# A change to a kernel

A Trainium2 kernel in raw Bass. Each change is traced through the code before it is run; then its result is given, and at the end why.

## The inputs

From the reference program:

~~~python
kernel_name = 'mk_flamingo_gated_d2_seqx_r4_d26c5f'
~~~

The reference program's inputs, by name, type and shape:

~~~text
x: float32 [1, 2048, 256]
ctx_1024: float32 [1, 1601, 256]
mask_BxS2_bk0: bool [1, 1601]
g_xattn: float32 [2]
g_ffn: float32 [2]
L0_xattn_g1: float32 [256]
L0_xattn_b1: float32 [256]
L0_xattn_g2: float32 [256]
L0_xattn_b2: float32 [256]
L0_xattn_Wq: float32 [256, 1024]
L0_xattn_Wkv: float32 [256, 2048]
L0_xattn_Wout: float32 [1024, 256]
L0_ffn_router_w: float32 [256, 8]
L0_ffn_router_b: float32 [8]
L0_ffn_W1: float32 [8, 256, 128]
L0_ffn_b1: float32 [8, 128]
L0_ffn_W2: float32 [8, 128, 256]
L0_ffn_b2: float32 [8, 256]
L1_xattn_Wq: float32 [256, 256]
L1_xattn_bq: float32 [256]
L1_xattn_Wk: float32 [256, 256]
L1_xattn_bk: float32 [256]
L1_xattn_Wv: float32 [256, 256]
L1_xattn_bv: float32 [256]
L1_xattn_Wo: float32 [256, 256]
L1_xattn_bo: float32 [256]
L1_ffn_w_gate: float32 [1024, 256]
L1_ffn_w_up: float32 [1024, 256]
L1_ffn_w_down: float32 [256, 1024]
~~~

## The kernel

This version passes the check below. Parts that the changes do not touch are left out, as marked.

~~~python
import concourse.bass as bass
from concourse import mybir
from contextlib import ExitStack
FP32 = mybir.dt.float32
FP16 = mybir.dt.float16
BF16 = mybir.dt.bfloat16
ALU = mybir.AluOpType
ACT = mybir.ActivationFunctionType
AX = mybir.AxisListType
P = 128
D = 256
DC = D // P
# ... lines 13 to 18 left out
QB = 512
NU = TOK // QB
HALF = P // 2
EPS = 1e-5
WSCALE = 16.0
# ... lines 24 to 50 left out
def allocate(nc, ctx):
    m = Memory()
    def sb(name, shape, dt=FP32):
        return ctx.enter_context(nc.sbuf_tensor(name, shape, dt))
# ... lines 55 to 60 left out
    m.tg = sb("tanh_gates", [P, 4])
    m.slot = [ctx.enter_context(nc.psum_tensor(f"slot{n}", [P, 1024], FP32)) for n in range(2)]
    m.bank = [ctx.enter_context(nc.psum_tensor(f"bank{n}", [P, 512], FP32)) for n in range(2)]
    m.wide = ctx.enter_context(nc.psum_tensor("wide", [P, 1024], FP32))
    return m
def stage_setup(nc, m, x_in, gates_in, rows, ctx_in):
    with Semaphores(nc, "setup") as sem, ExitStack() as ctx:
# ... lines 68 to 91 left out
        def _(act):
            act.wait_ge(gates_sem, 16)
            nc.scalar.activation(m.tg[:, :], gates[:, :], ACT.Tanh)
def stage_norm(nc, m, tag, src, nt, hi=None, lo=None, norms=1, affine=None, rows=None, ahead_of_use=(), context=None):
    groups = [list(range(a, min(a + 4, nt))) for a in range(0, nt, 4)] if rows is None else []
    with Semaphores(nc, tag) as sem, ExitStack() as ctx:
        def sb(name, shape, dt=FP32):
            return ctx.enter_context(nc.sbuf_tensor(f"{tag}_{name}", shape, dt))
# ... lines 100 to 139 left out
        def _(dve):
# ... lines 141 to 147 left out
            nc.vector.reciprocal(rstd[:, :], std[:, :]).then_inc(rstd_done, 1)
            dve.wait_ge(rstd_done, 1)
            dve.wait_ge(aggregated, nt)
            if norms == 2:
                nc.vector.tensor_tensor(var2[:, :], mv[:, :, 1], rstd[:, :], ALU.mult).then_inc(rstd_done, 1)
                dve.wait_ge(rstd_done, 2)
                nc.vector.tensor_tensor(var2[:, :], var2[:, :], rstd[:, :], ALU.mult).then_inc(var2_done, 1)
                dve.wait_ge(std_done, 2)
                nc.vector.reciprocal(var2[:, :], std[:, :]).then_inc(rstd_done, 1)
                dve.wait_ge(rstd_done, 3)
                nc.vector.tensor_tensor(rstd[:, :], rstd[:, :], var2[:, :], ALU.mult).then_inc(rstd_done, 1)
                dve.wait_ge(rstd_done, 4)
            for t in range(nt):
                nc.vector.tensor_scalar(xn[:, t, :], src[:, t, :], mv[:, t, 0:1], rstd[:, t:t + 1],
                                        ALU.subtract, ALU.mult).then_inc(normed, 1)
# ... lines 163 to 171 left out
        def _(act):
# ... lines 173 to 180 left out
            for g, tiles in enumerate(groups):
                w = len(tiles) * P
                for c in range(DC):
                    n = g * DC + c
                    act.wait_ge(turned, n + 1)
                    if affine is None:
                        nc.scalar.activation(hi[:, c, g * 512:g * 512 + w], m.slot[n % 2][:, 0:w], ACT.Copy).then_inc(hi_done, 1)
# ... lines 188 to 190 left out
                    nc.scalar.activation(y[:, n % 2, 0:w], m.slot[n % 2][:, 0:w], ACT.Identity,
                                         bias=gb[:, 1, c:c + 1], scale=gb[:, 0, c:c + 1]).then_inc(y_ready, 1)
                    act.wait_ge(y_ready, n + 1)
                    nc.scalar.activation(hi[:, c, g * 512:g * 512 + w], y[:, n % 2, 0:w], ACT.Copy).then_inc(hi_done, 1)
# ... lines 195 to 206 left out
class Latent:
    def __init__(self):
# ... lines 209 to 211 left out
        self.q_scale, self.gate = 0.125, 0
        self.ring = 6
        self.units = self.groups * NU
        self.steps = self.units * self.nt
        self.blocks = QB // P
        self.full = 7
        self.lead = self.nt + 4
        self.kchunks = [(a, 512) for a in range(0, NX * P, 512)] + [(NX * P + a, min(512, CTXP - a)) for a in range(0, CTXP, 512)]
        self.nx = NX * P // 512
        self.tail_at, self.tail = 1536, CTX - 1536
        self.vgroups = [list(range(a, min(a + 4, self.nt))) for a in range(0, self.nt, 4)]
# ... lines 223 to 231 stand in the diff
    NT, NL, R, S = a.nt, a.nl, a.ring, a.steps
    assert a.nkq == 12 and a.nv == 8 and len(a.turns) == a.kq_turns + a.v_turns
    with Semaphores(nc, "a0") as sem, ExitStack() as ctx:
        def sb(name, shape, dt=FP32):
            return ctx.enter_context(nc.sbuf_tensor(f"a0_{name}", shape, dt))
        w_st = sb("w_staged", [P, 3 * DC * P])
        w_hi, w_lo = sb("w_hi", [P, 3 * DC * P], FP16), sb("w_lo", [P, 3 * DC * P], FP16)
        w16, wscale = sb("w_scaled", [P, 3 * DC * P]), sb("w_scale", [P, 1])
        wo = [sb(f"wo{n}", [P, D]) for n in range(2)]
        kh = [sb(f"k_hi{n}", [P, a.keys], FP16) for n in range(2)]
        kl = [sb(f"k_lo{n}", [P, a.keys], FP16) for n in range(2)]
        qh = [sb(f"q_hi{n}", [P, TOK], FP16) for n in range(2)]
        ql = [sb(f"q_lo{n}", [P, TOK], FP16) for n in range(2)]
        val = [sb(f"val{n}", [P, NT, P]) for n in range(2)]
        prob = sb("prob", [P, R, 2 * QB])
        acc_v, acc_p = sb("acc_v", [P, 2, 2 * QB]), sb("acc_p", [P, 2, 2 * QB])
        shift = [sb(f"shift{n}", [P, a.blocks, P], FP16) for n in range(2)]
        ones16, ones = sb("ones16", [P, P], FP16), sb("ones", [P, HALF])
# ... lines 250 to 256 stand in the diff
        mbias = sb("mask_bias", [P, NT])
        pairs = m.wide[:, :].rearrange("p (h n) -> p h n", h=2)
        av, side = m.bank
        w_loaded, w_scaled, w_split, wo_loaded = sem("w_loaded"), sem("w_scaled"), sem("w_split"), sem("wo_loaded")
        wscale_set, mask_loaded, zeroed, prep = sem("wscale_set"), sem("mask_loaded"), sem("zeroed"), sem("prep")
        proj_done, hi_done, lo_done = sem("proj_done"), sem("hi_done"), sem("lo_done")
        masks_ready, zeroed_rows, replaced, v_done = sem("masks_ready"), sem("zeroed_rows"), sem("replaced"), sem("v_done")
        scores_ready, probs_ready, av_done = sem("scores_ready"), sem("probs_ready"), sem("av_done")
        max_ready, max_used = sem("max_ready"), sem("max_used")
# ... lines 266 to 272 stand in the diff
            return a.turns.index((u, t)) if (u, t) in a.turns else None
        def kq(g, c):
            return 12 * g + c + 1
        def vals(g, v):
            return 8 * g + v + 1
        order = [("proj", 0, i) for i in range(a.kq_turns + a.v_turns)]
        for w in range(a.units):
            for t in range(NT):
                order.append(("scores", w, t))
                i = proj_turn(w % NU, t)
                if i is not None and w // NU + 1 < a.groups:
                    order.append(("proj", w // NU + 1, i))
# ... lines 285 to 292 left out
        def half(what, z):
            return m.slot[slot_of[what]][:, z * QB:(z + 1) * QB]
        def key_chunk(c):
            return c if c < a.nx else c - NU if c >= a.nx + NU else None
        def chunk(g, c):
            n = key_chunk(c)
            if n is not None:
                at, w = a.kchunks[n]
                return kh[g % 2][:, at:at + w], kl[g % 2][:, at:at + w], w
            at = (c - a.nx) * QB
            return qh[g % 2][:, at:at + QB], ql[g % 2][:, at:at + QB], QB
        @block.sync
        def _(sp):
# ... lines 306 to 309 left out
            for g in range(1, a.groups):
                sp.wait_ge(w_split, g)
                sp.dma_start(w_st[:, :], w_in[g, :, :]).then_inc(w_loaded, 16)
                if g >= 2:
                    sp.wait_ge(out_ready, 2 * NU * (g - 1))
# ... lines 315 to 317 left out
        def _(pool):
            def split(g):
                scale = wscale[:, 0:1].broadcast_to([P, 3 * DC * P])
# ... lines 321 to 323 left out
                nc.gpsimd.tensor_tensor(w_hi[:, :], w_st[:, :], scale, ALU.mult)
                nc.gpsimd.tensor_tensor(w16[:, :], w_st[:, :], scale, ALU.mult).then_inc(w_scaled, 1)
                pool.wait_ge(w_scaled, g + 1)
                nc.gpsimd.tensor_tensor(w_lo[:, :], w16[:, :], w_hi[:, :], ALU.subtract).then_inc(w_split, 1)
            def add(w, t):
# ... lines 329 to 332 left out
                    pool.wait_ge(den_ready, w - 1)
                pool.wait_ge(probs_ready, k + 1)
                acc = acc_p[:, w % 2, :]
                before = acc
                if n == 0:
                    before = prob[:, (w * NT + a.pool_tiles[0]) % R, :]
                else:
                    pool.wait_ge(added_p, adds_p * w + n)
                nc.gpsimd.tensor_tensor(acc, before, prob[:, k % R, :], ALU.add).then_inc(added_p, 1)
            def add_up(w):
                pool.wait_ge(added_v, adds_v * (w + 1))
# ... lines 344 to 361 stand in the diff
            nc.gpsimd.memset(neg_max[:, :, :], 0.0)
            nc.gpsimd.memset(ones16[:, :], 1.0)
            nc.gpsimd.memset(ones[:, :], 1.0).then_inc(zeroed, 1)
            for w in range(a.units):
                g, u = divmod(w, NU)
                for t in range(NT):
                    if u == 0 and t == 4 and g + 1 < a.groups:
# ... lines 369 to 385 stand in the diff
                what = ("proj", g, i)
                for z in range(2):
                    act.wait_ge(proj_done, 20 * g + 2 * i + z + 1)
                    if i < a.kq_turns:
                        c = 2 * i + z
                        hi, _, w = chunk(g, c)
                        scale = (a.q_scale if key_chunk(c) is None else 1.0) / WSCALE
                        nc.scalar.activation(hi, half(what, z)[:, 0:w], ACT.Copy, scale=scale).then_inc(hi_done, 1)
                    else:
                        tiles = a.vgroups[2 * (i - a.kq_turns) + z]
                        dst = val[g % 2][:, tiles[0]:tiles[-1] + 1, :].rearrange("p t c -> p (t c)")
                        nc.scalar.activation(dst, half(what, z)[:, 0:len(tiles) * P], ACT.Copy, scale=1.0 / WSCALE).then_inc(v_done, 1)
            def take_raw(w):
                act.wait_ge(av_done, (w + 1) * NT)
# ... lines 400 to 410 stand in the diff
                if k >= R:
                    act.wait_ge(av_done, k - R + 1)
                    v, s = divmod(k - R, NT)
                    if s in a.pool_tiles:
                        act.wait_ge(added_p, adds_p * v + max(a.pool_tiles.index(s), 1))
                    else:
                        act.wait_ge(added_v, adds_v * v + max(a.dve_tiles.index(s), 1))
                slot = m.slot[slot_of["scores", w, t]]
                nc.scalar.activation(prob[:, k % R, :], slot[:, :], ACT.Exp, bias=mbias[:, t:t + 1]).then_inc(probs_ready, 1)
            for i in range(a.kq_turns + a.v_turns):
                project(0, i)
            act.wait_ge(prep, 1)
            for w in range(a.units):
                g, u = divmod(w, NU)
# ... lines 425 to 440 stand in the diff
                what = ("proj", g, i)
                for z in range(2):
                    c = 2 * i + z
                    hi, lo, w = chunk(g, c)
                    scale = (a.q_scale if key_chunk(c) is None else 1.0) / WSCALE
                    dve.wait_ge(hi_done, kq(g, c))
                    nc.vector.scalar_tensor_tensor(lo, half(what, z)[:, 0:w], scale, hi, ALU.mult, ALU.subtract).then_inc(lo_done, 1)
            def pair(n):
                w, i = divmod(n, NT)
                dve.wait_ge(max_ready, n + 1)
                if i == 0 and w >= 2:
# ... lines 452 to 465 left out
            def shift_of(w):
                dve.wait_ge(turned, w + 1)
                rows = side[:, 0:P].rearrange("p (o q) -> p o q", o=1).broadcast_to([P, a.blocks, P])
                mine = pick[:, :].rearrange("p (j o) -> p j o", o=1).broadcast_to([P, a.blocks, P])
                nc.vector.tensor_tensor(shift[w % 2][:, :, :], rows, mine, ALU.mult).then_inc(shift_ready, 1)
            def add(w, t):
                n, k = a.dve_tiles.index(t) - 1, w * NT + t
                if n < 0:
                    return
                if n == 0 and w >= 2:
                    dve.wait_ge(total_ready, w - 1)
                dve.wait_ge(probs_ready, k + 1)
                acc = acc_v[:, w % 2, :]
                before = acc
                if n == 0:
                    before = prob[:, (w * NT + a.dve_tiles[0]) % R, :]
                else:
                    dve.wait_ge(added_v, adds_v * w + n)
                nc.vector.tensor_tensor(acc, before, prob[:, k % R, :], ALU.add).then_inc(added_v, 1)
# ... lines 485 to 496 stand in the diff
            dve.wait_ge(masks_ready, 1)
            parts = [(x, ct, c) for x, ct in ((m.xh, m.ch), (m.xl, m.cl)) for c in range(DC)]
            for x, ct, c in parts:
                nc.vector.tensor_tensor(ct[:, c, :], ct[:, c, :], valid[:, :], ALU.mult).then_inc(zeroed_rows, 1)
            for n, (x, ct, c) in enumerate(parts):
                dve.wait_ge(zeroed_rows, n + 1)
                nc.vector.scalar_tensor_tensor(ct[:, c, :], hidden[:, :], x[:, c, 0:1], ct[:, c, :], ALU.mult, ALU.add).then_inc(replaced, 1)
            nc.vector.memset(mbias[:, 0:NL], 0.0)
            nc.vector.tensor_tensor(pick[:, :], m.ident[:, 0:a.blocks], m.ident[:, HALF:HALF + a.blocks], ALU.add)
            nc.vector.tensor_scalar(mbias[:, NL:NT], mcol_u8[:, :], -1.0, -MASKED, ALU.add, ALU.mult).then_inc(prep, 1)
            dve.wait_ge(prep, 1)
# ... lines 508 to 511 left out
                if n == NT - 1:
                    max_of(0)
            shift_of(0)
            for w in range(a.units):
                g, u = divmod(w, NU)
                for t in range(NT):
                    n = w * NT + t + a.lead
                    if n < S:
                        pair(n)
                    if t == a.last_pair and w + 1 < a.units:
                        max_of(w + 1)
                    if t == a.turn_at and w + 1 < a.units:
# ... lines 524 to 529 stand in the diff
                        add(w - 1, t + NT - 2)
                    i = proj_turn(u, t)
                    if i is not None and i < a.kq_turns and g + 1 < a.groups:
                        project(g + 1, i)
            for t in range(NT, NT + 2):
                if t - 2 in a.dve_tiles:
# ... lines 536 to 541 stand in the diff
                at = (what * DC + c) * P
                return part[:, at:at + P]
            def free_slot(what):
                n = order.index(what) if what[0] == "proj" else place[what]
                if n >= 2:
                    pe.wait_ge(*freed(n - 2))
            def project(g, i):
                what = ("proj", g, i)
                free_slot(what)
                pe.wait_ge(w_split, g + 1)
                for z in range(2):
                    out = half(what, z)
                    if i < a.kq_turns:
                        c = 2 * i + z
                        key = key_chunk(c) is not None
                        at, w = a.kchunks[key_chunk(c)] if key else ((c - a.nx) * QB, QB)
                        tokens = at < NL * P
# ... lines 559 to 561 left out
                        at -= 0 if tokens else NL * P
                        for q, (wt, lo) in enumerate([(w_hi, 0), (w_hi, 1), (w_lo, 0)]):
                            for d in range(DC):
                                ins = nc.tensor.matmul(out[:, 0:w], weights(wt, 1 if key else 0, d), src[lo][:, d, at:at + w],
                                                       start=(q == 0 and d == 0), stop=(q == 2 and d == DC - 1))
                    else:
                        for b, t in enumerate(a.vgroups[2 * (i - a.kq_turns) + z]):
                            src = (m.xh, m.xl) if t < NL else (m.ch, m.cl)
                            at = (t if t < NL else t - NL) * P
                            for q, (wt, lo) in enumerate([(w_hi, 0), (w_hi, 1), (w_lo, 0)]):
                                for d in range(DC):
                                    ins = nc.tensor.matmul(out[:, b * P:(b + 1) * P], src[lo][:, d, at:at + P], weights(wt, 2, d),
                                                           start=(q == 0 and d == 0), stop=(q == 2 and d == DC - 1))
                    ins.then_inc(proj_done, 1)
            def pair(n):
# ... lines 577 to 583 left out
                for j in blocks:
                    q0 = u * QB + j * P
# ... lines 586 to 594 left out
            def scores(w, t):
# ... lines 596 to 603 left out
                ks, qs = slice(t * P, (t + 1) * P), slice(u * QB, (u + 1) * QB)
# ... lines 605 to 613 left out
            def values(w, t):
                g, u = divmod(w, NU)
                k = w * NT + t
                if t == 0:
                    if u == 0:
                        pe.wait_ge(v_done, vals(g, a.nv - 1))
                    if w:
                        pe.wait_ge(raw_ready, w)
                pe.wait_ge(probs_ready, k + 1)
                for h in range(2):
                    r = slice(h * HALF, (h + 1) * HALF)
                    ins = nc.tensor.matmul(av[r, :], val[g % 2][:, t, r], prob[:, k % R, h * QB:(h + 1) * QB],
                                           start=(t == 0), stop=(t == NT - 1), tile_position=(0, h * HALF))
# ... lines 627 to 632 stand in the diff
                ins.then_inc(den_ready, 1)
            def outputs(w, z):
                g = w // NU
                if z == 0:
# ... lines 637 to 643 stand in the diff
                ins.then_inc(out_ready, 1)
# ... lines 645 to 651 stand in the diff
                project(0, i)
            for n in range(a.lead):
                if n == NT:
                    turn(0)
                pair(n)
                if n % 6 == 5 and n // 6 < a.v_turns:
                    project(0, a.kq_turns + n // 6)
            pe.wait_ge(prep, 1)
            for w in range(a.units):
                g, u = divmod(w, NU)
                for t in range(NT):
# ... lines 663 to 677 left out
                    if w and t == a.sums_at:
                        sums(w - 1)
                    for z in range(2):
                        if w and t == a.out_at[z]:
                            outputs(w - 1, z)
                    if t == a.turn_at and w + 1 < a.units:
# ... lines 684 to 687 left out
            last = a.units - 1
# ... lines 689 to 693 left out
class Attention:
    def __init__(self, name, latents, head, heads, q_scale, biased, gate):
# ... lines 696 to 704 left out
        self.gate = gate
# ... lines 706 to 713 left out
        self.nblock = QB // self.qblock
# ... lines 715 to 721 left out
        self.dve_tiles = [t for t in range(self.nt) if t not in self.pool_tiles] if not self.stacked else []
        if self.stacked:
            self.raw_at, self.den_after, self.pieces, self.att_at, self.out_after = 3, 4, 4, 9, 12
        else:
            self.raw_at, self.den_after, self.pieces, self.att_at, self.out_after = 2, 4, 2, 8, 12
        self.turn_after, self.res_at = 2, self.out_after + 2
        assert NU == 4 and AHEAD == 2
def stage_attention(nc, m, a, w_in, wo_in, mask_in, bv_in=None, bo_in=None, ahead_of_use=()):
    NT, NL, KEYS = a.nt, a.nl, a.keys
    NK, NV = len(a.kchunks), len(a.vgroups)
# ... lines 732 to 738 left out
    with Semaphores(nc, a.name) as sem, ExitStack() as ctx:
        def sb(name, shape, dt=FP32):
            return ctx.enter_context(nc.sbuf_tensor(f"{a.name}_{name}", shape, dt))
# ... lines 742 to 746 left out
        def weights(half, what, c):
            at = (what * DC + c) * P
            return half[:, at:at + P]
# ... lines 750 to 761 left out
        prob = sb("prob", [P, RP, 2 * QB])
        if not a.stacked:
            acc_v, acc_p = sb("acc_v", [P, 2, 2 * QB]), sb("acc_p", [P, 2, 2 * QB])
# ... lines 765 to 767 left out
        rden = sb("rden", [P, QB])
        att = sb("att", [P, QB])
        gated = sb("gated", [P, 2 * QB])
# ... lines 771 to 792 left out
        raw_ready = sem("raw_ready")
        den_ready, inverted = sem("den_ready"), sem("inverted")
        att_ready, out_ready = sem("att_ready"), sem("out_ready")
        gated_ready, res_added = sem("gated_ready"), sem("res_added")
# ... lines 797 to 820 left out
        for u in range(NU):
            for t, z in sorted(room[u]):
                for _ in range(room[u][t, z]):
                    n = len(banks[u])
                    used = banks[u][-1] if n else 1
                    banks[u].append((used + 1) % (3 if t > a.den_after + a.pieces else 2) if used < 2 else 0)
# ... lines 827 to 829 left out
        def consumed(k, i):
# ... lines 831 to 833 left out
            return gated_ready, place(i, u)
# ... lines 835 to 841 left out
        def _(sp):
# ... lines 843 to 851 left out
            def lay_q(u, i):
                wait(sp, scores_ready, i * STEPS + (u + 1) * NS if i is not None else 0)
                c = slice(u * QB, (u + 1) * QB)
# ... lines 855 to 865 left out
            def lay_shift(i, u):
                sp.wait_ge(shift_ready, i * NU + u + 1)
                for h in range(G):
                    dst = q_op[h][-1][HALF:HALF + 1, u * QB:(u + 1) * QB].rearrange("o (j q) -> o j q", q=QW)
# ... lines 870 to 885 left out
            def group(i, last=False):
# ... lines 887 to 891 left out
                sp.wait_ge(out_ready, place(i, 0))
# ... lines 893 to 921 left out
        def _(pool):
            def split(n):
                scale = wscale[:, 0:1].broadcast_to([P, 3 * DC * P])
                pool.wait_ge(w_loaded, n * 16 + 16)
                nc.gpsimd.tensor_tensor(w_hi[:, :], w_st[:, 0:3 * DC * P], scale, ALU.mult)
                if a.biased:
                    nc.gpsimd.tensor_tensor(qk_bias[:, :], w_st[:, 3 * DC * P:], bscale[:, :], ALU.mult)
                nc.gpsimd.tensor_tensor(w16[:, :], w_st[:, 0:3 * DC * P], scale, ALU.mult).then_inc(split16, 1)
                pool.wait_ge(split16, n + 1)
                nc.gpsimd.tensor_tensor(w_lo[:, :], w16[:, :], w_hi[:, :], ALU.subtract).then_inc(w_split, 1)
            def divide(i, u):
                pool.wait_ge(raw_ready, place(i, u))
                pool.wait_ge(inverted, place(i, u))
                nc.gpsimd.tensor_tensor(att[:, :], att[:, :], rden[:, :], ALU.mult).then_inc(att_ready, 1)
            def residual(i, u):
                pool.wait_ge(gated_ready, place(i, u))
                pool.wait_ge(res_added, place(i, u))
                o = (u - 1) % NU
                xs = m.x[:, 4 * o:4 * o + 4, :].rearrange("p t d -> p (t d)")
                nc.gpsimd.tensor_tensor(xs, gated[:, :], xs, ALU.add).then_inc(res_added, 1)
            def add_up(i, u):
                pool.wait_ge(added_v, summed(a.dve_tiles, i, u, 0))
                pool.wait_ge(added_p, summed(a.pool_tiles, i, u, 0))
                acc = acc_p[:, (u - 1) % 2, :]
                nc.gpsimd.tensor_tensor(acc, acc, acc_v[:, (u - 1) % 2, :], ALU.add).then_inc(total_ready, 1)
            def add(i, u, t):
# ... lines 948 to 958 left out
                nc.gpsimd.tensor_tensor(acc_p[:, u % 2, :], before, prob[:, k % RP, :], ALU.add).then_inc(added_p, 1)
            def group(i, last=False):
                for u in range(NU):
                    for t in range(NS):
# ... lines 963 to 967 left out
                        if t == a.att_at:
                            divide(i, u)
                        if t == a.res_at:
                            residual(i, u)
                        if t in a.pool_tiles:
                            add(i, u, t)
# ... lines 974 to 991 left out
            if a.biased:
                for t in range(NX):
                    nc.gpsimd.tensor_tensor(m.x[:, t, :], m.x[:, t, :], bos[:, :], ALU.add)
            nc.gpsimd.memset(gated[:, 0:1], 0.0).then_inc(res_added, 1)
# ... lines 996 to 1000 left out
            divide(a.groups, 0)
            residual(a.groups, 0)
        @block.scalar
        def _(act):
            def project_values(it):
                g0, y0 = groups_before(it), y_before(it)
                for n, tiles in enumerate(a.vgroups):
# ... lines 1008 to 1010 left out
                    if a.biased:
                        act.wait_ge(y_used, y0 + n - RY + 1)
                        nc.scalar.activation(y[:, n % RY, 0:w], src, ACT.Copy, scale=1.0 / WSCALE).then_inc(proj_read, 1)
                    else:
                        dst = val[:, tiles[0]:tiles[-1] + 1, :].rearrange("p t c -> p (t c)")
                        nc.scalar.activation(dst, src, ACT.Copy, scale=1.0 / WSCALE).then_inc(proj_read, 1)
            def project_next(it, n0):
# ... lines 1018 to 1020 left out
                for j in range(NKQ):
                    n, b = n0 + j, (yn + j) % RY
                    c0, w = a.kchunks[j][:2] if j < NK else ((j - NK) * QB, QB)
# ... lines 1024 to 1029 left out
                    scale = (1.0 if j < NK else a.q_scale) / WSCALE
                    if a.biased:
                        bias = qk_bias[:, 1:2] if j < NK else qk_bias[:, 0:1]
                        nc.scalar.activation(y[:, b, 0:w], src, ACT.Identity, bias=bias, scale=scale)
                        nc.scalar.activation(hi, src, ACT.Identity, bias=bias, scale=scale).then_inc(proj_read, 1)
                    else:
                        nc.scalar.activation(y[:, b, 0:w], src, ACT.Copy, scale=scale)
                        nc.scalar.activation(hi, src, ACT.Copy, scale=scale).then_inc(proj_read, 1)
            def take_raw(i, u):
                act.wait_ge(av_done, (i * NU + u) * NT + 1)
                nc.scalar.activation(att[:, :], m.bank[(u - 1) % 2][:, :], ACT.Copy).then_inc(raw_ready, 1)
            def gate_outputs(i, u, slot):
                act.wait_ge(out_ready, place(i, u))
                nc.scalar.activation(gated[:, :], m.slot[slot][:, :], ACT.Copy, scale=m.tg[:, a.gate:a.gate + 1]).then_inc(gated_ready, 1)
            def group(i, last=False):
                project_values(i + 1)
                if not a.stacked:
                    act.wait_ge(added_p, summed(a.pool_tiles, i, 0, 0))
                    act.wait_ge(added_v, summed(a.dve_tiles, i, 0, 0))
                for u in range(NU):
                    if u == NEXT_AT and not last:
                        project_next(i + 1, NV)
                    for t in range(NS):
# ... lines 1053 to 1058 left out
                        if k >= RP:
                            o = (k - RP) // PAIRS
                            act.wait_ge(av_done, i * TILES + o + 2)
                            for tiles, added in ((a.pool_tiles, added_p), (a.dve_tiles, added_v)):
# ... lines 1063 to 1076 left out
        def _(dve):
# ... lines 1078 to 1095 left out
            link(nc.vector.tensor_scalar(mbias[:, NL:NT], mcol_u8[:, :], -1.0, -MASKED, ALU.add, ALU.mult))
            if a.biased:
# ... lines 1098 to 1100 left out
                link(nc.vector.tensor_scalar(bos[:, :], bo[:, :], m.tg[:, a.gate:a.gate + 1], None, ALU.mult))
            nc.vector.memset(rden[:, 0:1], 0.0).then_inc(prep, 1)
            nc.vector.memset(rden[:, 1:2], 0.0).then_inc(av_done, 1)
            nc.vector.memset(rden[:, 2:3], 0.0).then_inc(added_p, 1)
            nc.vector.memset(rden[:, 3:4], 0.0).then_inc(added_v, 1)
            def project_values(it, group):
                g0 = groups_before(it)
                for n, tiles in enumerate(a.vgroups if a.biased else []):
# ... lines 1109 to 1111 left out
                    nc.vector.tensor_tensor(val[:, tiles[0]:tiles[-1] + 1, :],
                                            y[:, n % RY, 0:w * P].rearrange("p (t c) -> p t c", c=P),
                                            row.broadcast_to([P, w, P]), ALU.add).then_inc(y_used, 1)
            def project_next(it, n0):
                g0, yn = groups_before(it), n0 if a.biased else 0
                for j in range(NKQ):
                    key = j < NK
                    c0, w = a.kchunks[j][:2] if key else ((j - NK) * QB, QB)
# ... lines 1120 to 1123 left out
                    if key and not a.kchunks[j][2]:
                        b0 = c0 - NL * P
                        km = kmask[:, b0:b0 + w]
                        nc.vector.scalar_tensor_tensor(km, hi[:, c0:c0 + w], k0, valid[:, b0:b0 + w],
                                                       ALU.subtract, ALU.mult).then_inc(kmask_part, 1)
                        dve.wait_ge(kmask_part, it * (NK - NL // 4) + (j - NL // 4) + 1)
                        nc.vector.tensor_scalar(km, km, k0, None, ALU.add)
# ... lines 1131 to 1151 left out
            def add(i, u, t):
                if t not in a.dve_tiles[1:]:
                    return
                n, k = a.dve_tiles.index(t) - 1, u * NT + t
# ... lines 1156 to 1158 left out
                if n == 0:
                    before = prob[:, (u * NT + a.dve_tiles[0]) % RP, :]
                else:
                    before = acc_v[:, u % 2, :]
                    dve.wait_ge(added_v, summed(a.dve_tiles, i, u, n))
                nc.vector.tensor_tensor(acc_v[:, u % 2, :], before, prob[:, k % RP, :], ALU.add).then_inc(added_v, 1)
            def invert(i, u, piece):
                if piece == 0:
                    dve.wait_ge(den_ready, place(i, u))
                c = slice(piece * QB // a.pieces, (piece + 1) * QB // a.pieces)
                ins = nc.vector.reciprocal(rden[:, c], m.bank[(u - 1) % 2][:, c])
                if piece == a.pieces - 1:
                    ins.then_inc(inverted, 1)
            def group(i, last=False):
                project_values(i + 1, i)
                for u in range(NU):
# ... lines 1175 to 1178 left out
                    for t in range(NS):
                        if 0 <= t - a.den_after - 1 < a.pieces:
# ... lines 1181 to 1186 left out
                        if not a.stacked:
                            if t:
                                add(i, u, t - 1)
                            elif u:
                                add(i, u - 1, NT - 1)
                    if finding:
                        max_of_unit(ahead(i, u))
                if not a.stacked:
                    add(i, NU - 1, NT - 1)
# ... lines 1196 to 1207 left out
            for piece in range(a.pieces):
                invert(a.groups, 0, piece)
        @block.tensor
        def _(pe):
# ... lines 1212 to 1224 left out
            def project_next(it, n0):
                g0 = groups_before(it)
                wait(pe, w_split, 1 if n0 == 0 else 0)
                for j in range(NKQ):
                    n, key = n0 + j, j < NK
                    c0, w, tokens = a.kchunks[j] if key else ((j - NK) * QB, QB, True)
# ... lines 1231 to 1248 left out
            def wide_free(unit, bank):
                if max_before[bank] is None and bank == 2:
                    pe.wait_ge(inverted, unit - AHEAD + 1)
# ... lines 1252 to 1267 left out
            def scores(i, u, s, k, groups, beside):
# ... lines 1269 to 1276 left out
                for z in range(2):
                    h = first_head + z
                    for n in range(n_pass):
                        ins = nc.tensor.matmul(m.slot[k % 2][:, z * QB:(z + 1) * QB], k_op[h][n][:, t * P:(t + 1) * P],
                                               q_op[h][n][:, u * QB:(u + 1) * QB], start=(n == 0), stop=(n == n_pass - 1))
# ... lines 1282 to 1284 left out
            def values(i, u, t, groups):
# ... lines 1286 to 1292 left out
                for h in range(G):
                    r = slice(h * PITCH, (h + 1) * PITCH)
                    ins = nc.tensor.matmul(m.bank[u % 2][r, :], val[:, t, r], prob[:, (k + h // 2) % RP, h % 2 * QB:(h % 2 + 1) * QB],
                                           start=(t == 0), stop=(t == NT - 1), tile_position=(0, h * PITCH))
                ins.then_inc(av_done, 1)
            def sums(i, u):
                pe.wait_ge(raw_ready, place(i, u))
                if a.stacked:
                    nc.tensor.matmul(m.bank[(u - 1) % 2][:, :], spread[:, :], att[:, :], start=True, stop=True).then_inc(den_ready, 1)
                    return
                pe.wait_ge(total_ready, place(i, u))
                for h in range(2):
                    ins = nc.tensor.matmul(m.bank[(u - 1) % 2][h * HALF:(h + 1) * HALF, :], ones[:, :],
                                           acc_p[:, (u - 1) % 2, h * QB:(h + 1) * QB], start=True, stop=True)
                ins.then_inc(den_ready, 1)
            def outputs(i, u, slot):
                if u == 1:
                    pe.wait_ge(wo_loaded, i * 16 + 16)
                pe.wait_ge(att_ready, place(i, u))
                for j in range(QB // P):
                    ins = nc.tensor.matmul(m.slot[slot][:, j * D:(j + 1) * D], att[:, j * P:(j + 1) * P], wo[:, :], start=True, stop=True)
                ins.then_inc(out_ready, 1)
# ... lines 1315 to 1365 left out
    def sb(name, shape):
        return ctx.enter_context(nc.sbuf_tensor(f"moe_{name}", shape, FP32))
# ... lines 1368 to 1373 left out
def stage_experts(nc, m, gate, weights):
    NB = TOK // QB
    STEPS = NB * NE
    with Semaphores(nc, "moe") as sem, ExitStack() as ctx:
        def sb(name, shape, dt=FP32):
            return ctx.enter_context(nc.sbuf_tensor(f"moe_{name}", shape, dt))
# ... lines 1380 to 1390 left out
        h = sb("hidden", [P, 2, QB])
        y, y_h, y_l = sb("y", [P, 2, QB]), sb("y_hi", [P, 2, QB], FP16), sb("y_lo", [P, 2, QB], FP16)
# ... lines 1393 to 1414 left out
        def _(act):
            for n, (w, hi, lo, s) in enumerate(splits):
                nc.scalar.activation(flat(w), flat(w), ACT.Copy, scale=s).then_inc(w_hi_done, 1)
                act.wait_ge(w_hi_done, 2 * n + 1)
                nc.scalar.activation(flat(hi), flat(w), ACT.Copy).then_inc(w_hi_done, 1)
            act.wait_ge(shifted, 1)
            nc.scalar.activation(flat(lg), flat(lg), ACT.Exp).then_inc(exp_done, 1)
            for g in range(NB):
                act.wait_ge(wt_turned, g + 1)
                nc.scalar.activation(wt_h[:, g * QB:(g + 1) * QB], sbank(g), ACT.Copy).then_inc(wt_read, 1)
            for n in range(STEPS):
# ... lines 1426 to 1429 left out
                nc.scalar.activation(h[:, n % 2, :], hbank(n), ACT.Gelu, bias=b1[:, e:e + 1], scale=1.0 / WSCALE).then_inc(h_done, 1)
# ... lines 1431 to 1433 left out
                nc.scalar.activation(y_h[:, n % 2, :], y[:, n % 2, :], ACT.Copy).then_inc(yh_done, 1)
        @block.vector
        def _(dve):
# ... lines 1437 to 1444 left out
            link(nc.vector.tensor_scalar(tgs[:, :], m.tg[:, gate:gate + 1], 1.0 / WSCALE, None, ALU.mult))
# ... lines 1446 to 1448 left out
            link(nc.vector.scalar_tensor_tensor(lg[:, :, :], logits, 1.0 / WSCALE, rbb, ALU.mult, ALU.add))
# ... lines 1450 to 1454 left out
            link(nc.vector.reciprocal(total[:, :], total[:, :]))
            link(nc.vector.tensor_tensor(lg[:, :, :], lg[:, :, :], col(total), ALU.mult))
# ... lines 1457 to 1459 left out
            link(nc.vector.tensor_tensor(pair_sum[:, :], top[:, :, 0], top[:, :, 1], ALU.add))
            link(nc.vector.reciprocal(pair_sum[:, :], pair_sum[:, :]))
# ... lines 1462 to 1466 left out
            link(nc.vector.tensor_tensor(left[:, :, :], left[:, :, :], lg[:, :, :], ALU.mult))
            nc.vector.tensor_tensor(wt[:, :, 0:NE], left[:, :, :], col(pair_sum), ALU.mult).then_inc(weights_done, 1)
            for g in range(NB):
                dve.wait_ge(wt_read, g + 1)
                nc.vector.tensor_tensor(wt_l[:, g * QB:(g + 1) * QB], sbank(g), wt_h[:, g * QB:(g + 1) * QB],
                                        ALU.subtract).then_inc(wt_ready, 1)
            def residual(b):
                dve.wait_ge(step_used, (b + 1) * NE)
                for z in range(2):
                    xs = m.x[:, 4 * b + 2 * z:4 * b + 2 * z + 2, :].rearrange("p t d -> p (t d)")
                    ins = nc.vector.scalar_tensor_tensor(xs, obank(b, z), tgs[:, 0:1], xs, ALU.mult, ALU.add)
                ins.then_inc(out_used, 1)
            for n in range(STEPS):
# ... lines 1480 to 1482 left out
                nc.vector.tensor_tensor(y[:, n % 2, :], sbank(n), h[:, n % 2, :], ALU.mult).then_inc(y_done, 1)
                dve.wait_ge(yh_done, n + 1)
                nc.vector.tensor_tensor(y_l[:, n % 2, :], y[:, n % 2, :], y_h[:, n % 2, :], ALU.subtract).then_inc(yl_done, 1)
                if b and e == 1:
                    residual(b - 1)
            residual(NB - 1)
        @block.tensor
        def _(pe):
# ... lines 1491 to 1499 left out
            def first(n):
# ... lines 1501 to 1507 left out
                for wv, half in ((w1_h, m.xh), (w1_h, m.xl), (w1_l, m.xh)):
                    for c in range(DC):
                        ins = nc.tensor.matmul(hbank(n), wv[:, c, e, :], half[:, c, b * QB:(b + 1) * QB], start=(q == 0), stop=(q == 5))
                        q += 1
                ins.then_inc(h_ready, 1)
            def spread(n):
# ... lines 1514 to 1516 left out
                for q, half in enumerate((wt_h, wt_l)):
                    ins = nc.tensor.matmul(sbank(n), pick[:, e, :], half[:, b * QB:(b + 1) * QB], start=(q == 0), stop=(q == 1))
                ins.then_inc(spread_ready, 1)
            def second(n):
                b, e = divmod(n, NE)
                if e == 0:
                    if b >= 2:
                        pe.wait_ge(out_used, b - 1)
                    for j in range(4):
                        for q, (half, bv) in enumerate(((wt_h, b2_h), (wt_h, b2_l), (wt_l, b2_h))):
                            nc.tensor.matmul(obank(b, j // 2)[:, (j % 2) * D:(j % 2 + 1) * D],
                                             half[:, b * QB + j * P:b * QB + (j + 1) * P], bv[:, :],
# ... lines 1529 to 1553 left out
def stage_quantised(nc, m, xn, gate, wf, out):
    KF = FF // P
    with Semaphores(nc, "ffn") as sem, ExitStack() as ctx:
        def sb(name, shape, dt=FP32):
            return ctx.enter_context(nc.sbuf_tensor(f"ffn_{name}", shape, dt))
# ... lines 1559 to 1584 left out
        def _(dve):
# ... lines 1586 to 1591 left out
            for n in range(3):
                ins = nc.vector.tensor_reduce(wsum[:, n:n + 1], wf[n][:, :], AX.X, ALU.add, apply_absolute_value=True)
# ... lines 1594 to 1598 left out
            link(nc.vector.reciprocal(ascale[:, :], amax[:, :]))
            nc.vector.tensor_scalar(ascale[:, :], ascale[:, :], 127.0, None, ALU.mult)
            link(nc.vector.tensor_scalar(adq[:, :], amax[:, :], 1.0 / 127.0, None, ALU.mult))
            dve.wait_ge(wmean_done, 1)
            link(nc.vector.tensor_scalar(wmean[:, :], m.bank[0][:, 0:3], 1.0 / (FF * D), 1e-5, ALU.mult, ALU.max))
            link(nc.vector.reciprocal(wscale[:, :], wmean[:, :]))
            nc.vector.tensor_scalar(gs[:, :], adq[:, :], wmean[:, 0:1], None, ALU.mult)
            nc.vector.tensor_scalar(gain[:, :], wmean[:, 2:3], m.tg[:, gate:gate + 1], None, ALU.mult)
            nc.vector.tensor_scalar(us[:, :], adq[:, :], wmean[:, 1:2], None, ALU.mult).then_inc(scales_ready, 1)
            for n in range(3):
                link(nc.vector.tensor_scalar(wf[n][:, :], wf[n][:, :], wscale[:, n:n + 1], ROUND, ALU.mult, ALU.add))
# ... lines 1610 to 1614 left out
            def residual(t):
                dve.wait_ge(down_ready, t + 1)
                nc.vector.scalar_tensor_tensor(m.x[:, t, :], m.bank[1][:, 0:D], hdq[:, t % 2:t % 2 + 1], m.x[:, t, :], ALU.mult, ALU.add).then_inc(x_done, 1)
            take_x(0)
            take_x(1)
            for t in range(NX):
                dve.wait_ge(up_ready, t + 1)
                dve.wait_ge(silu_done, t + 1)
                nc.vector.scalar_tensor_tensor(hh[:, t % 2, :], m.slot[1][:, :], us[:, t:t + 1], sg[:, t % 2, :],
                                               ALU.mult, ALU.mult).then_inc(h_done, 1)
# ... lines 1625 to 1627 left out
                link(nc.vector.tensor_scalar(mx, mx, 1e-5, 1.0 / 127.0, ALU.max, ALU.mult))
                link(nc.vector.reciprocal(hscale[:, t % 2:t % 2 + 1], mx))
                link(nc.vector.tensor_scalar(hh[:, t % 2, :], hh[:, t % 2, :], hscale[:, t % 2:t % 2 + 1], ROUND, ALU.mult, ALU.add))
                nc.vector.tensor_scalar(hh[:, t % 2, :], hh[:, t % 2, :], ROUND, 127.0, ALU.subtract, ALU.min).then_inc(hi_ready, 1)
                link(nc.vector.tensor_scalar(hdq[:, t % 2:t % 2 + 1], mx, gain[:, :], None, ALU.mult))
                if t:
                    residual(t - 1)
                if t + 2 < NX:
                    take_x(t + 2)
            residual(NX - 1)
        @block.gpsimd
        def _(pool):
            pool.wait_ge(scales_ready, 1)
            for t in range(NX):
                if t >= 2:
                    pool.wait_ge(xt_turned, t - 1)
                nc.gpsimd.tensor_scalar(xi[:, t % 2, :], xn[:, t, :], ascale[:, t:t + 1], ROUND, ALU.mult, ALU.add).then_inc(xi_part, 1)
                pool.wait_ge(xi_part, t + 1)
                nc.gpsimd.tensor_scalar(xi[:, t % 2, :], xi[:, t % 2, :], ROUND, 127.0, ALU.subtract, ALU.min).then_inc(xi_ready, 1)
        def take_h(t, act):
# ... lines 1648 to 1650 left out
            nc.scalar.activation(ht[:, t % 2, :, :].rearrange("p k q -> p (k q)"), m.wide[:, :], ACT.Copy).then_inc(ht_ready, 1)
        @block.scalar
        def _(act):
            act.wait_ge(scales_ready, 1)
            for t in range(NX):
# ... lines 1656 to 1658 left out
                nc.scalar.activation(sg[:, t % 2, :], m.slot[0][:, :], ACT.Silu, scale=gs[:, t:t + 1]).then_inc(silu_done, 1)
# ... lines 1660 to 1802 left out
~~~

## The check

Each version is built for the chip and then run in the instruction-level simulator with its race detector on. The run must end, and the outputs must be finite and agree with the reference within bounds. A version can fail by a data race, a semaphore race, a deadlock, NaN or inf, wrong values, a read of memory that it has not written, or a refusal by the build. The simulator fills memory that was never written with NaN and refuses most reads of bytes that still belong to an earlier tile.

## Change 1, to the kernel above

~~~diff
--- before.py
+++ after.py
@@ -223,9 +223,9 @@
         self.nk, self.nkq, self.nv = len(self.kchunks), len(self.kchunks) + NU, len(self.vgroups)
         self.kq_turns, self.v_turns = self.nkq // 2, self.nv // 2
         self.turns = [(0, 11), (0, 21), (1, 11), (1, 21), (2, 5), (2, 11), (2, 21), (3, 5), (3, 11), (3, 21)]
-        self.sums_at, self.invert_at, self.pieces, self.divide_at, self.out_at = 9, 10, 4, 14, (17, 19)
+        self.sums_at, self.invert_at, self.pieces, self.divide_at, self.out_at = 9, 12, 4, 16, (17, 19)
         self.last_pair, self.turn_at = 24, 25
-        self.dve_tiles = [2, 7, 12, 17, 22, 27]
+        self.dve_tiles = [5, 7, 9, 15, 17]
         self.pool_tiles = [t for t in range(self.nt) if t not in self.dve_tiles]
 def stage_latent(nc, m, w_in, wo_in, mask_in):
     a = Latent()
@@ -250,7 +250,7 @@
         pick = sb("pick", [P, a.blocks])
         part_max = sb("part_max", [P, 2, 2, a.blocks, a.full + 1])
         neg_max = sb("neg_max", [P, 2, HALF])
-        rden, att, gated = sb("rden", [P, QB]), sb("att", [P, QB]), sb("gated", [P, 2, QB])
+        att = sb("att", [P, QB])
         valid_u8 = sb("valid_u8", [P, CTXP], mybir.dt.uint8)
         valid, hidden = sb("valid", [P, CTXP], FP16), sb("hidden", [P, CTXP], FP16)
         mcol_u8 = sb("mcol_u8", [P, NCT], mybir.dt.uint8)
@@ -266,7 +266,7 @@
         neg_ready, turned, shift_ready = sem("neg_ready"), sem("turned"), sem("shift_ready")
         added_v, added_p, total_ready = sem("added_v"), sem("added_p"), sem("total_ready")
         raw_ready, den_ready, inverted = sem("raw_ready"), sem("den_ready"), sem("inverted")
-        att_ready, out_ready, gated_ready, res_added = sem("att_ready"), sem("out_ready"), sem("gated_ready"), sem("res_added")
+        att_ready, out_ready, res_added = sem("att_ready"), sem("out_ready"), sem("res_added")
         block = ctx.enter_context(nc.Block())
         adds_v, adds_p = len(a.dve_tiles) - 1, len(a.pool_tiles) - 1
         def proj_turn(u, t):
@@ -344,18 +344,6 @@
                 pool.wait_ge(added_p, adds_p * (w + 1))
                 acc = acc_p[:, w % 2, :]
                 nc.gpsimd.tensor_tensor(acc, acc, acc_v[:, w % 2, :], ALU.add).then_inc(total_ready, 1)
-            def divide(w):
-                pool.wait_ge(raw_ready, w + 1)
-                pool.wait_ge(inverted, w + 1)
-                nc.gpsimd.tensor_tensor(att[:, :], att[:, :], rden[:, :], ALU.mult).then_inc(att_ready, 1)
-            def residual(w, z):
-                n = 2 * w + z
-                pool.wait_ge(gated_ready, n + 1)
-                if n:
-                    pool.wait_ge(res_added, n)
-                at = 4 * (w % NU) + 2 * z
-                xs = m.x[:, at:at + 2, :].rearrange("p t d -> p (t d)")
-                nc.gpsimd.tensor_tensor(xs, gated[:, z, :], xs, ALU.add).then_inc(res_added, 1)
             nc.gpsimd.memset(wscale[:, :], WSCALE).then_inc(wscale_set, 1)
             pool.wait_ge(wscale_set, 1)
             split(0)
@@ -369,17 +357,9 @@
                         split(g + 1)
                     if w and t == 2:
                         add_up(w - 1)
-                    if w and t == a.divide_at:
-                        divide(w - 1)
-                    for z in range(2):
-                        if w and t == a.out_at[z] + 2:
-                            residual(w - 1, z)
                     if t in a.pool_tiles:
                         add(w, t)
             add_up(a.units - 1)
-            divide(a.units - 1)
-            residual(a.units - 1, 0)
-            residual(a.units - 1, 1)
         @block.scalar
         def _(act):
             def project(g, i):
@@ -400,11 +380,6 @@
                 if w:
                     act.wait_ge(out_ready, 2 * w)
                 nc.scalar.activation(att[:, :], av[:, :], ACT.Copy).then_inc(raw_ready, 1)
-            def gate_half(w, z):
-                act.wait_ge(out_ready, 2 * w + z + 1)
-                if w:
-                    act.wait_ge(res_added, 2 * w + z - 1)
-                nc.scalar.activation(gated[:, z, :], side[:, :], ACT.Copy, scale=m.tg[:, a.gate:a.gate + 1]).then_inc(gated_ready, 1)
             def weigh(w, t):
                 k = w * NT + t
                 act.wait_ge(scores_ready, k + 1)
@@ -425,16 +400,11 @@
                 for t in range(NT):
                     if w and t == 2:
                         take_raw(w - 1)
-                    for z in range(2):
-                        if w and t == a.out_at[z] + 1:
-                            gate_half(w - 1, z)
                     weigh(w, t)
                     i = proj_turn(u, t)
                     if i is not None and g + 1 < a.groups:
                         project(g + 1, i)
             take_raw(a.units - 1)
-            gate_half(a.units - 1, 0)
-            gate_half(a.units - 1, 1)
         @block.vector
         def _(dve):
             def project(g, i):
@@ -485,12 +455,19 @@
             def invert(w, piece):
                 if piece == 0:
                     dve.wait_ge(den_ready, w + 1)
-                    if w:
-                        dve.wait_ge(att_ready, w)
                 c = slice(piece * QB // a.pieces, (piece + 1) * QB // a.pieces)
-                ins = nc.vector.reciprocal(rden[:, c], side[:, c])
-                if piece == a.pieces - 1:
-                    ins.then_inc(inverted, 1)
+                nc.vector.reciprocal(side[:, c], side[:, c]).then_inc(inverted, 1)
+            def divide(w):
+                dve.wait_ge(raw_ready, w + 1)
+                dve.wait_ge(inverted, a.pieces * (w + 1))
+                nc.vector.tensor_tensor(att[:, :], att[:, :], side[:, :], ALU.mult).then_inc(att_ready, 1)
+            def residual(w, z):
+                dve.wait_ge(out_ready, 2 * w + z + 1)
+                if w >= NU:
+                    dve.wait_ge(res_added, 2 * (w - NU) + z + 1)
+                at = 4 * (w % NU) + 2 * z
+                xs = m.x[:, at:at + 2, :].rearrange("p t d -> p (t d)")
+                nc.vector.scalar_tensor_tensor(xs, side[:, :], m.tg[:, a.gate:a.gate + 1], xs, ALU.mult, ALU.add).then_inc(res_added, 1)
             dve.wait_ge(mask_loaded, 32)
             nc.vector.tensor_copy(valid[:, :], valid_u8[:, :])
             nc.vector.tensor_scalar(hidden[:, :], valid_u8[:, :], -1.0, 1.0, ALU.mult, ALU.add).then_inc(masks_ready, 1)
@@ -524,6 +501,11 @@
                         shift_of(w + 1)
                     if w and 0 <= t - a.invert_at < a.pieces:
                         invert(w - 1, t - a.invert_at)
+                    if w and t == a.divide_at:
+                        divide(w - 1)
+                    for z in range(2):
+                        if w and t == a.out_at[z] + 1:
+                            residual(w - 1, z)
                     if t - 2 in a.dve_tiles:
                         add(w, t - 2)
                     elif w and t + NT - 2 in a.dve_tiles:
@@ -536,6 +518,9 @@
                     add(a.units - 1, t - 2)
             for piece in range(a.pieces):
                 invert(a.units - 1, piece)
+            divide(a.units - 1)
+            residual(a.units - 1, 0)
+            residual(a.units - 1, 1)
         @block.tensor
         def _(pe):
             def weights(part, what, c):
@@ -627,6 +612,8 @@
                 ins.then_inc(av_done, 1)
             def sums(w):
                 pe.wait_ge(total_ready, w + 1)
+                if w:
+                    pe.wait_ge(res_added, 2 * w)
                 for h in range(2):
                     ins = nc.tensor.matmul(side[h * HALF:(h + 1) * HALF, :], ones[:, :], acc_p[:, w % 2, h * QB:(h + 1) * QB],
                                            start=True, stop=True, tile_position=(0, h * HALF))
@@ -637,7 +624,7 @@
                     pe.wait_ge(att_ready, w + 1)
                     pe.wait_ge(wo_loaded, 16 * (g + 1))
                 else:
-                    pe.wait_ge(gated_ready, 2 * w + 1)
+                    pe.wait_ge(res_added, 2 * w + 1)
                 for b in range(2):
                     j = 2 * z + b
                     ins = nc.tensor.matmul(side[:, b * D:(b + 1) * D], att[:, j * P:(j + 1) * P], wo[g % 2][:, :], start=True, stop=True)
@@ -645,7 +632,7 @@
             def turn(w):
                 pe.wait_ge(neg_ready, w + 1)
                 if w >= 2:
-                    pe.wait_ge(gated_ready, 2 * (w - 1))
+                    pe.wait_ge(res_added, 2 * (w - 1))
                 nc.tensor.transpose(side[:, 0:P], neg_max[:, :, :].rearrange("p h c -> p (h c)"), m.ident[:, :]).then_inc(turned, 1)
             place = {what: n for n, what in enumerate(order)}
             for i in range(a.kq_turns):
~~~

### Trace

1. The diff, in order.
 - Constants: `invert_at` 10→12, `divide_at` 14→16, `dve_tiles` becomes `[5, 7, 9, 15, 17]`; `pool_tiles` is the complement.
 - Buffers: `rden` and `gated` go; `att` stays. Semaphore `gated_ready` goes.
 - Pool: `divide` and `residual` removed, loop and tail.
 - ACT: `gate_half` removed, loop and tail.
 - DVE: `invert` works in place on PSUM `side`, one `inverted` per piece; new `divide` (`att`, `side`) and `residual` (`m.x`, `side`, `m.tg`), calls at t=16, 18, 20 and in the tail.
 - PE: `sums` gains a `res_added` wait; `outputs` z=1 and `turn` move from `gated_ready` to `res_added`.

2. Are the counts consistent? `adds_v` = 4, with `adds_p` following from the complement. DVE `add(w, t - 2)` runs at t=7 (index 0, returns), 9, 11, 17, 19, giving four increments. The tail and the wrap branch `t + NT - 2 in a.dve_tiles` never fire: `a.nv == 8` in groups of four puts NT at 29 or more, so t+NT-2 is at least 27. `add_up(w)` waits `adds_v * (w + 1)` = 4, 8, and so on. The sums agree.

3. Can the six-slot `prob` ring be overwritten early? DVE's first pair is tiles 5 and 7; tile 5 stays live until tile 7 is added. `weigh(w, 11)` reuses slot 5 and waits `adds_v * v + max(0, 1)`, the first add, issued at DVE t=9. `weigh(13)` waits 1, `weigh(15)` waits 2 (tile 9), `weigh(21)` waits 3 (tile 15), `weigh(23)` waits 4 (tile 17). Pool's first pair is 0 and 1, guarded in the same way by `added_p`. Each reuse is behind its reader's count.

4. Does `acc_v` survive? Its first write for w≥2 waits `total_ready` ≥ w-1, which means `add_up(w-2)` has completed. Later adds wait `adds_v * w + n`. `add_up(w)` needs all four. This holds at w=2 (`total_ready` 1) and at the last unit.

5. Operand legality. `reciprocal(side, side)` is fp32 in PSUM on the Vector engine, one tensor input, with 4-byte writes. `divide` takes `att` from SBUF and `side` from PSUM. `residual` takes `side` from PSUM, `xs` from SBUF, and a [P, 1] scalar. The Trainium skill's PSUM page allows at most one tensor input from PSUM and 4-byte PSUM writes; all three comply. Shapes: `side` is [P, 512], `xs` is two tiles of 256 = 512, `att` is 512. `m.tg` was written by the setup stage.

6. In-place `side` within a unit. `sums(w)` writes both halves and increments `den_ready` on the last matmul; matmuls complete in order. DVE piece 0 waits `den_ready` ≥ w+1; pieces 1 to 3 follow on the same engine over disjoint 128-column ranges. `divide(w)` waits `inverted` ≥ 4(w+1): 4 for w=0, 8 for w=1. The read-after-write on DVE is therefore covered by a semaphore, which matters because the skill says queue order alone is not enough there. `att_ready` then increments.

7. `outputs(w, 0)` waits `att_ready` ≥ w+1, so the divide has finished reading `side` and writing `att`. `residual(w, 0)` waits `out_ready` ≥ 2w+1. `outputs(w, 1)` waits `res_added` ≥ 2w+1, exactly that residual. `residual(w, 1)` waits 2w+2. For w=0 the values are `out_ready` 1, `res_added` 1, `out_ready` 2, `res_added` 2. For w=5: 11, 11, 12, 12. No PE write overlaps a DVE read of the bank. `start=True` clears the written bits, so DVE's PSUM writes leave nothing to accumulate onto.

8. Does `turn(w + 1)` at t=25 overwrite live outputs? It waits `res_added` ≥ 2w, the total after `residual(w-1, 1)`. At w=1, `turn(2)` waits 2. `turn(1)` runs before any `sums`. Against `shift_of(0)`: `turn(1)` waits `neg_ready` 2; the incrementing line is in omitted code, but the call `max_of(1)` follows `shift_of(0)` on DVE.

9. Does `sums(w)` overwrite the `side` columns that `shift_of(w + 1)` reads? The old last DVE add was tile 27, issued after `shift_of` at t=25, so `added_v` then `total_ready` also ordered this. Now tile 17 is added at t=19, before `shift_of`, and that chain is lost. The new wait, `res_added` ≥ 2w, is met at DVE t=20, also before t=25, so it does not restore it. The remaining order is `shift_ready`: `scores(w+1, t)` consumes `shift[(w+1) % 2]`, and PE must wait for it before unit w+1, well before `sums(w)` at t=9 of that unit. The wait is in omitted lines 596 to 603; those lines are unchanged, and DVE writes `shift` in the same instruction that reads `side`. Without such a wait the scores themselves would already race on `shift`. For the last unit `turn` has no successor, and the new wait covers `residual(last-1, 1)`, which protects the tail `sums`.

10. `att` across units. `take_raw(w)` on ACT waits `out_ready` ≥ 2w, when both `outputs(w-1, z)` have read `att`, and these came after `att_ready` w. `divide(w)` waits `raw_ready` ≥ w+1. No unordered pair remains. Dropping `att_ready` from `invert` goes with `rden`.

11. `m.x`: each slice is revisited after NU=4 units. `residual(4, 0)` waits `res_added` ≥ 1, `residual(4, 1)` waits 2; the previous writer's number is 2(w-4)+z+1. Slices within one pass are disjoint. All `res_added` increments come from DVE, which is strict FIFO, so no increment from another engine can meet a wait. `inverted` and `att_ready` also have a single source.

12. Deadlock inside a unit? DVE t=12 waits for PE `sums(w-1)` at t=9, which needs `total_ready` w. Pool gives that at t=2 after `added_v` 4w, complete at DVE t=19 of unit w-1. PE `outputs` z=0 at t=17 needs DVE t=16; DVE t=18 needs PE t=17; PE t=19 needs DVE t=18; DVE t=20 needs PE t=19. Every edge points to a smaller t. `divide` at t=16 needs `take_raw(w-1)` at ACT t=2, which needs `out_ready` 2(w-1) from PE t=19 of unit w-1.

13. Ring waits against the new DVE blocking. While DVE waits at t=12 it has issued the add of tile 9 (t=11), so ACT can go to `weigh(20)` as far as DVE tiles matter. While it waits at t=18, tile 15 is added, so ACT reaches `weigh(22)`; PE at t=17 needs scores only a few tiles ahead. DVE projection turns at 5, 11 and 21 wait for ACT work after `weigh(5)`, `weigh(11)` and `weigh(21)`; the last two need DVE adds at t=9 and t=17, both earlier. The exact PE lead is in omitted lines 663 to 677, but the margin is several tiles.

14. Tail: DVE performs four inverts, then `divide`, then two residuals. PE's tail calls are left out; `sums(last)` needs `add_up(last)` and `res_added` 2·last, reached at DVE t=20 of the last unit. No printed line still names `rden`, `gated` or `gated_ready` in this stage. SBUF use falls.

15. Weighing. No fault emerges. The riskiest new situation is `sums` writing `side` after `shift_of` with the `added_v` chain gone; it closes through the wait that scores must have on `shift_ready`, which is not printed. The riskiest new access, the in-place reciprocal in PSUM, is closed by `dve.wait_ge(inverted, a.pieces * (w + 1))` and `pe.wait_ge(att_ready, w + 1)`. The forecast is a pass.

Verdict before the run: it passes the check (chance of passing: 87 in 100).

### Result

The version passed the check. It also gave the right result on a Trainium2 chip.

## Why change 1 passed

A near version failed with a data race:

~~~text
PsumBankConflict: PSUM bank conflict (core 0): PE WRITE(bank1) and the earlier DVE READ(bank1) both use PSUM bank 5, partitions 0-31, and nothing orders them: the earlier instruction is DVE instruction #1557 and engine PE is only synchronized with DVE instructions through #1556.
[cut]
~~~

From that version to this one:

~~~diff
--- before.py
+++ after.py
@@ -613,4 +613,6 @@
             def sums(w):
                 pe.wait_ge(total_ready, w + 1)
+                if w:
+                    pe.wait_ge(res_added, 2 * w)
                 for h in range(2):
                     ins = nc.tensor.matmul(side[h * HALF:(h + 1) * HALF, :], ones[:, :], acc_p[:, w % 2, h * QB:(h + 1) * QB],
~~~

The weakest place is `side` (`m.bank[1]`) in the last unit. `residual(w - 1, 1)` reads it at DVE t=20. The last DVE add is now tile 17, at t=19, so `total_ready` proves DVE progress only up to that add. In earlier units `turn(w + 1)` at t=25 waits `res_added` ≥ 2w before the next `sums(w)`. The last unit has no such turn. There only the new `pe.wait_ge(res_added, 2 * w)` in `sums` orders the final matmuls after that residual.

The near version lacks exactly this wait. Its message names a PE write and an earlier DVE read of bank1, with PE synchronized through #1556 and the read at #1557. That fits the tile-17 add followed by the residual; likely, as the message names neither function. In the last unit no `pair`, `turn` or projection falls between those two.

The deciding rule is in the Trainium skill's PSUM page: two engines on one bank and quadrant need a semaphore. Within a unit, `den_ready`, `out_ready`, `res_added` and `att_ready` give that order.

The trace in hindsight. The forecast was right. Step 9 decided it with its last sentence: the new wait covers `residual(last-1, 1)` before the tail `sums`, where `turn` has no successor. The near version's message supports this. Step 15 ranks the `shift_of` read as riskiest instead, but names its closing line honestly as unprinted.

The counts recompute: `adds_v` 4, ring waits 1, 1, 2, 3, 4, `res_added` 11 and 12 at w=5, and 2·last at t=20.

Steps 8, 9, 13 and 14 rest partly on left-out lines: the `neg_ready` increment, the `shift_ready` wait in scores, the PE lead and the tail calls. The pass settles those doubts for the checker, and the chip run gave the right result.

To carry over. When a change moves PSUM reads to another engine and shortens that engine's accumulation list, check in the last unit what the old completion count still covers, since a guard inside a step skipped there (`turn`) is gone.
